# A change to a kernel

A Trainium2 kernel in raw Bass. Each change is traced through the code before it is run; then its result is given, and at the end why.

## The kernel

This version passes the check below. Parts that the changes do not touch are left out, as marked.

~~~python
# ... lines 1 to 4 stand in the diff
I32, U32 = mybir.dt.int32, mybir.dt.uint32
ALU = mybir.AluOpType
ACT = mybir.ActivationFunctionType
AX = mybir.AxisListType
P = 128
B, L, E, H = 128, 64, 128, 16
D = E // H
D1 = D + 1
T = B * L
NT = T // P
GT = 4
NG = NT // GT
GW = GT * P
NE, HID, TOPK = 8, 256, 2
LAGS = 5
NPAIR = NE * (NE - 1) // 2
NPW = 32
NXI = NPAIR
XS = NXI // 2
UNROLL = 8
NX = 8
AHEAD = 5
PACK = 4
W_E = 2 * HID + 2 * E
# ... lines 29 to 34 stand in the diff
HEADS = [(0, 6), (6, 11), (11, 16)]
def need(eng, sem, count):
    if not (isinstance(count, int) and count <= 0):
        eng.wait_ge(sem, count)
def bcast_rows(ap, rows, width):
    return bass.AP(ap.tensor, 0, [[0, rows], [1, width]])
def build(nc, x, ctx_t, ctx_r, wqkv_p, b_all, wo, wq2, wk2, wv2t, wo2, bq2, bk2, bv2, scale, w_router, w_up, w_down,
          tri, stri, ident, iota, dest, walk, place, out):
    with ExitStack() as ctx:
        def sb(name, shape, dt=F32):
            return ctx.enter_context(nc.sbuf_tensor(name, shape, dt))
        def sem(name):
            return ctx.enter_context(nc.semaphore(name))
        def sems(name, n):
            return [sem(f"{name}{i}") for i in range(n)]
        gram_d = nc.dram_tensor("gram_d", (B * L * 2 * L,), F32).ap()
        prob_d = nc.dram_tensor("prob_d", (B * 2 * L,), F32).ap()
        xs_d = nc.dram_tensor("xs_d", (T, ROW), F32).ap()
# ... lines 53 to 56 left out
        wr_s = sb("wr_s", [P, NE])
        w_s = sb("w_s", [P, NE * W_E])
        diag = w_s[:, 0:L * L].rearrange("p (t l) -> p t l", t=L)
        w_up_s = w_s[:].rearrange("p (e w) -> p e w", e=NE)[:, :, 0:2 * HID]
        w_down_s = w_s[:].rearrange("p (e w) -> p e w", e=NE)[:, :, 2 * HID:W_E]
        tri_s, stri_s, id_s = sb("tri_s", [P, P]), sb("stri_s", [P, P]), sb("id_s", [P, P])
        iota_s = sb("iota_s", [P, 160])
        walk_s = sb("walk_s", [P, (NTAB + 1) * NPAIR + 3])
        sums_of = walk_s[:, 0:NTAB * NPAIR].rearrange("p (m c) -> p m c", m=NTAB)
# ... lines 66 to 71 left out
        stri_b, ones_b = sb("stri_b", [P, P], BF16), sb("ones_b", [P, P], BF16)
# ... lines 73 to 80 left out
        X = sb("X", [P, NT, E])
# ... lines 82 to 89 left out
        shared = sb("shared", [P, GT * H * D1 * D])
# ... lines 91 to 106 left out
        top8, top_at, top_f = sb("top8", [P, 8]), sb("top_at", [P, 8], U32), sb("top_f", [P, 8])
        kept = [sb(f"kept{i}", [P, L]) for i in range(2)]
        away, masked, scores = sb("away", [P, L]), sb("masked", [P, L]), sb("scores", [P, L])
        neg_max, prob, prob_sum, prob_r = sb("neg_max", [P, 1]), sb("prob", [P, L]), sb("prob_sum", [P, 1]), sb("prob_r", [P, 1])
# ... lines 111 to 130 stand in the diff
        tile_f, tile_c, off_f = (sb(n, [P, 1]) for n in ("tile_f", "tile_c", "off_f"))
        end_f, far, off_x = (sb(n, [P, 1]) for n in ("end_f", "far", "off_x"))
        wide_f = sb("wide_f", [P, 2 * NPAIR])
# ... lines 134 to 137 left out
        row_u = sb("row_u", [P, NT + NXI], U32)
# ... lines 139 to 141 left out
        live, live_e = sb("live", [P, 2, NT]), sb("live_e", [P, 2, NT])
        item_r, live_x, item_x = sb("item_r", [P, NT, 2]), sb("live_x", [P, NXI]), sb("item_x", [P, NXI])
# ... lines 144 to 149 stand in the diff
        is_tile = [shared[:, SORT + i * NSORT * NT:SORT + (i + 1) * NSORT * NT].rearrange("p (k c) -> p k c", c=NT) for i in range(2)]
        SORT += 2 * NSORT * NT
        is_high = [shared[:, SORT + i * NSORT * NT:SORT + (i + 1) * NSORT * NT].rearrange("p (k c) -> p k c", c=NT) for i in range(2)]
        row_t = shared[:, SORT + 2 * NSORT * NT:SORT + 2 * NSORT * NT + P]
        xg = [shared[:, i * ROW:(i + 1) * ROW] for i in range(NX)]
        yg = [shared[:, NX * ROW + i * E:NX * ROW + (i + 1) * E] for i in range(NX)]
# ... lines 156 to 164 left out
        bank = [ctx.enter_context(nc.psum_tensor(f"bank{i}", [P, 512], F32)) for i in range(8)]
        settled = sem("settled")
        const_in = sem("const_in")
        w_in = sem("w_in")
        bias_ch = sem("bias_ch")
        setup, padded = sem("setup"), sem("padded")
# ... lines 171 to 175 left out
        a_tr, a_xT, a_proj, a_pev, a_f, a_outer = (sem(n) for n in ("a_tr", "a_xT", "a_proj", "a_pev", "a_f", "a_outer"))
        b_run, b_mul, b_red = sem("b_run"), sem("b_mul"), sem("b_red")
        c_den, c_on, c_tr, c_oT, c_y, c_x1, c_st, c_mv, c_ve, c_rs = (
            sem(n) for n in ("c_den", "c_on", "c_tr", "c_oT", "c_y", "c_x1", "c_st", "c_mv", "c_ve", "c_rs"))
        d_xh, d_tr, d_xT, d_k, d_kT, d_q, d_qT, d_gram, d_gd = (
            sem(n) for n in ("d_xh", "d_tr", "d_xT", "d_k", "d_kT", "d_q", "d_qT", "d_gram", "d_gd"))
        gram_out = sems("gram_out", 2)
        diag_in, mean_ch, mean_mm, prob_e = sem("diag_in"), sem("mean_ch"), sem("mean_mm"), sem("prob_e")
        prob_out, circ_0, circ_in = sem("prob_out"), sem("circ_0"), sems("circ_in", 2)
        fold_wide, fold_mm, fold_w, fold_ch = (sem(n) for n in ("fold_wide", "fold_mm", "fold_w", "fold_ch"))
# ... lines 186 to 196 stand in the diff
        o_low, o_tile, o_high, o_mm = (sem(n) for n in ("o_low", "o_tile", "o_high", "o_mm"))
        e_mr, e_s = sem("e_mr"), sem("e_s")
        r_ch, r_mm, r_idx = sem("r_ch"), sem("r_mm"), sem("r_idx")
        x_tr, x_xT, x_up, x_silu, x_h, x_ht, x_hT, x_dn, x_xl, x_y = (
            sem(n) for n in ("x_tr", "x_xT", "x_up", "x_silu", "x_h", "x_ht", "x_hT", "x_dn", "x_xl", "x_y"))
        x_eq, x_gt, x_z, x_acc = sem("x_eq"), sem("x_gt"), sem("x_z"), sem("x_acc")
        xg_in, yg_out = sems("xg_in", NX), sems("yg_out", NX)
# ... lines 204 to 207 left out
        def settle(eng):
            eng.sem_inc(settled, 1)
# ... lines 210 to 222 left out
        def stage(n, i, shift):
            if i is None and not 0 <= n + shift < NG:
                return None
            return grp(n + shift, i)
        def pairs(eng, count, body):
            body(0)
# ... lines 229 to 238 stand in the diff
                return (j, m - XS, m % NX, m // NX) if -XS <= j < NT else None
            return UNROLL * i + j, UNROLL * i + m - XS, m % NX, UNROLL // NX * i + m // NX
# ... lines 241 to 253 left out
        def _(sp):
# ... lines 255 to 303 left out
            def circ_load(g, p, r):
                for h in range(2):
                    src = bass.AP(prob_d.tensor, g * (GT * 2 * 2 * L) + (h * 2 * L + 1), [[1, L], [2 * 2 * L, GT], [1, L]])
                    sp.dma_start(circ[p][h * L:(h + 1) * L, :, h * L:(h + 1) * L], src).then_inc(circ_in[p], 16)
            sp.wait_ge(d_k, NG)
            for g in range(2):
                ctx_load(*grp(g))
            sp.wait_ge(mean_ch, MEAN_STEPS)
            sp.dma_start(bass.AP(prob_d.tensor, 0, [[2 * L, P], [1, 2 * L]]), prob2[:].rearrange("p a l -> p (a l)")
                         ).then_inc(prob_out, 16)
            sp.wait_ge(prob_out, 16)
# ... lines 315 to 336 stand in the diff
            pool.memset(vo3[:], 0.0).then_inc(padded, 1)
            pool.memset(ones3[:], 1.0).then_inc(setup, 1)
            pool.memset(power[:], -0.5).then_inc(setup, 1)
# ... lines 340 to 346 stand in the diff
            pool.memset(used[0][:], 0.0).then_inc(s_used, 1)
            pool.wait_ge(setup, 5)
            def rstd(g, p, stats, seen, ve, ve_sem, rs, rs_sem, mr, mr_sem, nb, nb_sem, normed):
                need(pool, rs_sem, g)
                pool.wait_ge(seen, GT * g + GT)
                settle(pool)
                nc.gpsimd.tensor_scalar(ve[:], stats[p][:, :, 1], 1.0, LN_EPS, ALU.mult, ALU.add).then_inc(ve_sem, 1)
                pool.wait_ge(ve_sem, g + 1)
                need(pool, normed, GT * (g - 1))
                nc.gpsimd.tensor_tensor(rs[p][:], ve[:], power[:], ALU.pow).then_inc(rs_sem, 1)
# ... lines 357 to 391 left out
            def cross_slot(n):
# ... lines 393 to 413 stand in the diff
                need(pool, o_mm, b - 1)
                nc.gpsimd.tensor_tensor(
                    is_high[b % 2], is_tile[b % 2],
                    row_pos[:, b * NSORT:(b + 1) * NSORT].unsqueeze(2).broadcast_to([P, NSORT, NT]), ALU.mult).then_inc(o_high, 1)
            def gather(m):
# ... lines 419 to 425 left out
                nc.gpsimd.indirect_dma_start(xg[q], None, xs_d[:, :], bass.IndirectOffsetOnAxis(ap=rows, axis=0)
                                             ).then_inc(xg_in[q], 16)
            def write_rows(j):
                q = j % NX
                pool.wait_ge(x_y, XS + j + 1)
                settle(pool)
# ... lines 432 to 438 stand in the diff
                gather(m)
# ... lines 440 to 448 left out
        def _(act):
# ... lines 450 to 464 left out
            def norm(g, p, rs, nb, nb_sem, dst, dst_sem):
                act.wait_ge(nb_sem, g + 1)
                for k in range(GT):
                    nc.scalar.activation(dst[:, k, :], X[:, bass.ds(GT * g + k, 1), :].rearrange("p a b -> p (a b)"),
                                         ACT.Identity, bias=nb[p][:, k:k + 1], scale=rs[p][:, k:k + 1]).then_inc(dst_sem, 1)
            def slot(n, i):
# ... lines 471 to 503 left out
                if d:
# ... lines 505 to 507 left out
                    nc.scalar.activation(gd[p][:], bank[6][:, 0:GT * L].rearrange("p (t l) -> p t l", t=GT)
                                         .unsqueeze(2).broadcast_to([P, GT, 2, L]), ACT.Copy).then_inc(d_gd, 1)
            slots(act, slot)
            act.wait_ge(mean_ch, MEAN_EXP)
            nc.scalar.activation(prob[:], scores[:], ACT.Exp, bias=neg_max[:, 0:1]).then_inc(prob_e, 1)
# ... lines 513 to 533 stand in the diff
                if v:
                    g, p, r = v
# ... lines 536 to 543 stand in the diff
                xt, up, ht = (expert_stage(n, i, k) for k in (2, 1, 0))
                if xt:
# ... lines 546 to 549 left out
                    wide = (1 + new) * P
                    nc.scalar.activation(xgT[p][:, 0:wide], bank[0][:, 0:wide], ACT.Copy).then_inc(x_xT, 1)
# ... lines 552 to 557 left out
                if ht:
# ... lines 559 to 563 left out
                    if i is not None or j >= 0:
                        need(act, x_z, j - 1)
                        nc.scalar.activation(xl[p], xg[q][:, 0:E], ACT.Identity, scale=xg[q][:, SLOPE:SLOPE + 1],
                                             bias=xg[q][:, MEAN:MEAN + 1]).then_inc(x_xl, 1)
            expert_slots(act, expert_slot)
        @block.vector
        def _(dve):
# ... lines 571 to 587 left out
            def stats(g, p, st, st_sem, mv, mv_sem, seen, per_group):
                need(dve, mv_sem, GT * g)
                settle(dve)
                for k in range(GT):
                    nc.vector.bn_stats(st[:, k, :], X[:, bass.ds(GT * g + k, 1), :].rearrange("p a b -> p (a b)")
                                       ).then_inc(st_sem, 1)
                dve.wait_ge(st_sem, GT * g + GT)
                need(dve, seen, per_group * (g - 1))
# ... lines 596 to 601 stand in the diff
                for c, (lo, hi) in enumerate(HEADS):
# ... lines 603 to 605 left out
                    nc.vector.tensor_tensor(
                        R[:, lo:hi], bank[2 + c][:, 0:n_h * D1 * D].rearrange("p (h e d) -> p h e d", h=n_h, e=D1),
                        qq.unsqueeze(2).broadcast_to([P, n_h, D1, D]), ALU.mult).then_inc(b_mul, 1)
# ... lines 609 to 651 left out
            dve.wait_ge(w_in, N_W)
            nc.vector.tensor_copy(xs[:, :, DEST:DEST + 1].bitcast(U32), dest_s[:].unsqueeze(2)).then_inc(s_gate, 1)
            nc.vector.tensor_copy(bv2_wide[:], bv2_s[:, 0:1].broadcast_to([P, P])).then_inc(fold_wide, 1)
            nc.vector.tensor_scalar(wr_s[:], wr_s[:], scale_s[:, 0:1], None, ALU.mult).then_inc(setup, 1)
# ... lines 656 to 663 stand in the diff
                def step(ins):
# ... lines 665 to 705 left out
            mean_step(nc.vector.tensor_reduce(prob_sum[:], prob[:], AX.X, ALU.add))
            mean_step(nc.vector.reciprocal(prob_r[:], prob_sum[:]))
            falling = bass.AP(prob[:].tensor, L - 1, [[L, P], [0, 2], [-1, L - 1]])
            mean_step(nc.vector.tensor_scalar(prob2[:, :, 1:L], falling, prob_r[:, 0:1], None, ALU.mult), False)
# ... lines 710 to 786 stand in the diff
                nonlocal n
                n += 1
# ... lines 789 to 796 stand in the diff
            r_step(nc.vector.tensor_scalar(wide_f[:, 0:NPAIR], pair_of, start, None, ALU.mult))
            assert n == START_READY
            r_step(nc.vector.tensor_scalar(at_s[:], at_i[:], 7, None, ALU.arith_shift_right))
            r_step(nc.vector.tensor_copy(tile_f[:], at_s[:]))
# ... lines 801 to 811 stand in the diff
            r_step(nc.vector.tensor_scalar(place_h[:], place_i[:], 7, None, ALU.arith_shift_right))
            r_step(nc.vector.tensor_copy(high[:], place_h[:]))
            r_step(nc.vector.scalar_tensor_tensor(low[:], high[:], -float(P), place_f[:], ALU.mult, ALU.add))
            for b in range(NT // NSORT):
                own = slice(b * NSORT, (b + 1) * NSORT)
                need(dve, o_high, b - 1)
                nc.vector.tensor_tensor(is_tile[b % 2], iota_s[:, 0:NT].unsqueeze(1).broadcast_to([P, NSORT, NT]),
                                        high[:, own].unsqueeze(2).broadcast_to([P, NSORT, NT]), ALU.is_equal).then_inc(o_tile, 1)
# ... lines 820 to 823 left out
            tiles = bank[2][:, 0:NXI]
# ... lines 825 to 846 left out
            wide = NT + PACK + 1
# ... lines 848 to 858 left out
            def expert_slot(n, i):
# ... lines 860 to 889 left out
                if down:
                    j, t, q, r = down
                    p = (n - 1) % 2
                    if i is None and j < 0:
                        for h in range(2):
                            k = 2 * (j + XS) + h
                            at = nc.vector.value_load(tile_i[0:1, k:k + 1], min_val=0, max_val=NT - 1)
# ... lines 897 to 914 left out
        def _(pe):
            def mm(o, l, r, start=True, stop=True):
                return nc.tensor.matmul(o, l, r, start=start, stop=stop, skip_group_check=True)
            def transposes(o, src):
                for k in range(GT):
                    last = nc.tensor.transpose(o[:, k * P:(k + 1) * P], src[:, k, :], id_s[:])
# ... lines 921 to 935 left out
            def slot(n, i):
# ... lines 937 to 959 left out
                if c:
# ... lines 961 to 964 left out
                    for k in range(GT):
                        last = mm(bank[6][:, k * P:(k + 1) * P], oT[:, k * P:(k + 1) * P], wo_s[:], False, k == GT - 1)
# ... lines 967 to 985 left out
                if d:
# ... lines 987 to 992 left out
                    for k in range(GT):
                        for h in range(2):
                            cols = slice(k * P + h * L, k * P + h * L + L)
                            last = mm(bank[6][h * L:h * L + L, k * L:(k + 1) * L], k2T[:, cols], q2T[:, cols])
# ... lines 997 to 1004 left out
            mm(bank[2][:, 0:E], ones3[:], b_o2, True, False)
            mm(bank[2][:, 0:E], bv2_wide[:], wo2_s[:], False, True).then_inc(fold_mm, 1)
            pe.wait_ge(mean_ch, MEAN_READY)
            mm(bank[0][:, 0:L], ones_f[:], mean[:]).then_inc(mean_mm, 1)
            pe.wait_ge(mean_ch, MEAN_READY + 1)
# ... lines 1010 to 1016 stand in the diff
                    need(pe, f_xT, g)
                    for k in range(GT):
                        last = nc.tensor.transpose(bank[3][:, k * P:(k + 1) * P], xs[:, GT * g + k, 0:E], id_s[:])
                    last.then_inc(f_tr, 1)
                if e:
                    g, p, r = e
                    pe.wait_ge(e_u, g + 1)
                    pe.wait_ge(circ_in[p], 32 * r + 32)
                    need(pe, e_x2, g)
# ... lines 1026 to 1041 stand in the diff
                    need(pe, e_u, g)
                    mm(bank[0][:], ones3[:], b_vo, True, False)
                    for k in range(GT):
                        last = mm(bank[0][:, k * P:(k + 1) * P], ct[p][:, k * P:(k + 1) * P], wvo_s[:], False, k == GT - 1)
                    last.then_inc(e_v, 1)
# ... lines 1047 to 1056 stand in the diff
            mm(bank[0][:, 0:NPAIR], ones_f[0:NPAIR, :], wide_f[0:NPAIR, 0:NPAIR]).then_inc(r_mm, 1)
            pe.wait_ge(r_ch, TILE_READY)
            mm(bank[2][:, 0:NXI], ones_f[0:NPAIR, :], wide_f[0:NPAIR, NPAIR:2 * NPAIR]).then_inc(r_mm, 1)
            for b in range(NT // NSORT):
                pe.wait_ge(o_low, b + 1)
                pe.wait_ge(o_high, b + 1)
                for k in range(NSORT):
                    last = mm(bank[1][0:NT, 0:P], is_high[b % 2][:, k, :], is_low[b % 2][:, k, :],
# ... lines 1065 to 1075 left out
            def weights(n, i, shift, h, first, width):
                j = n + shift
                if i is None and j < 0:
                    at = NEW_EXPERT[2 * (j + XS) + h] * W_E + first
# ... lines 1080 to 1083 left out
            def expert_slot(n, i):
                tr, up, ht, down = (expert_stage(n, i, k) for k in (2, 1, 0, -1))
                at = n if i is None else UNROLL * i + n
# ... lines 1087 to 1094 left out
                if tr:
# ... lines 1096 to 1098 left out
                    for h, (qq, rr) in enumerate(new_pair(j) if new else [(q, r)]):
                        pe.wait_ge(xg_in[qq], 16 * rr + 16)
                        last = nc.tensor.transpose(bank[0][:, h * P:(h + 1) * P], xg[qq][:, 0:E], id_s[:])
# ... lines 1102 to 1110 left out
                if ht:
# ... lines 1112 to 1114 left out
                    for k in range(4):
                        last = nc.tensor.transpose(bank[5][:, k * P:(k + 1) * P],
                                                   hid[p][k // 2][:, k % 2 * P:(k % 2 + 1) * P], id_s[:])
                    last.then_inc(x_ht, 1)
                if down:
# ... lines 1120 to 1123 left out
                    for k in range(4):
                        h = k // 2
                        to = h if new else 0
                        last = mm(bank[6 + p][:, to * P:(to + 1) * P], hidT[p][:, k * P:(k + 1) * P],
# ... lines 1128 to 1141 left out
    for last, now in zip(walk, walk[1:]):
# ... lines 1143 to 1149 left out
NEW_EXPERT = [held[h] for held, h in zip(HELD, FRESH)]
# ... lines 1151 to 1156 left out
N_W = 16 * 16
# ... lines 1158 to 1171 left out
    before = np.zeros((NPAIR + 1, NPAIR))
# ... lines 1173 to 1175 left out
        return next((m for m in range(k + 1, NPAIR) if FRESH[m] == h), NPAIR)
# ... lines 1177 to 1179 left out
        last = [before[ends(k - 1, h)] if k else 0 for h in range(2)]
# ... lines 1181 to 1222 left out
~~~

## The check

Each version is built for the chip and then run in the instruction-level simulator with its race detector on. The run must end, and the outputs must be finite and agree with the reference within bounds. A version can fail by a data race, a semaphore race, a deadlock, NaN or inf, wrong values, a read of memory that it has not written, or a refusal by the build. The simulator fills memory that was never written with NaN and refuses most reads of bytes that still belong to an earlier tile. The race detector takes semaphore waits and drains, with what follows from them, as order. Queue order serves between TensorE's matmuls and transposes, except in the row-tile case below; on another engine it does not order a compute instruction's write after an earlier compute instruction's read, whatever the distance. It also counts as data races, when nothing orders them, two engines on one PSUM bank and 32-partition quadrant, reads included; two matmuls from different row tiles of one tiling mode into one bank and quadrant; and two Pool instructions in which different Q7 cores both read or both write the same 16 partitions, the cores being counted from each operand's start partition. A wait on an engine's compute instruction covers its earlier compute instructions. Most reads of SBUF or PSUM bytes last written under another tensor's name are refused, padding included.

## Change 1, to the kernel above

~~~diff
--- before.py
+++ after.py
@@ -1,4 +1,5 @@
 from contextlib import ExitStack
+import math
 import concourse.bass as bass
 from concourse import mybir
 F32, BF16 = mybir.dt.float32, mybir.dt.bfloat16
@@ -29,6 +30,10 @@
 ROW = E + 7
 DEST, EXPERT, GATE, SLOPE, MEAN = E, E + 1, E + 3, E + 5, E + 6
 NTAB = 4
+BATCHES = [(0, 4), (4, 4), (8, 4), (12, 3), (15, 1)]
+NB = len(BATCHES)
+MAXB = max(ng for _, ng in BATCHES) * GT
+SEL_SCORED, SEL_GAP, SEL_PICKED = 6, 9, 15
 NSORT = 8
 LN_EPS, ATT_EPS, RMS_EPS = 1e-5, 1e-6, 1e-6
 DIAG_PARTS = [(0, 8), (8, 14), (14, 16)]
@@ -111,20 +116,17 @@
         prob2 = sb("prob2", [P, 2, L])
         circ = [sb(f"circ{i}", [P, GT, P]) for i in range(2)]
         u = [sb(f"u{i}", [P, GT, E]) for i in range(2)]
-        st_e, mv_e = sb("st_e", [P, GT, 6]), [sb(f"mv_e{i}", [P, GT, 2]) for i in range(2)]
-        vv_e = [sb(f"vv_e{i}", [P, 2 * GT]) for i in range(2)]
-        rs_e = [sb(f"rs_e{i}", [P, 2 * GT]) for i in range(2)]
-        vr_e, mr_e, power2 = sb("vr_e", [P, GT]), sb("mr_e", [P, GT]), sb("power2", [P, 2 * GT])
-        nb_e = [sb(f"nb_e{i}", [P, GT]) for i in range(2)]
+        st_e, mv_e = sb("st_e", [P, GT, 6]), sb("mv_e", [P, NT, 2])
+        vv_e, rs_e = sb("vv_e", [P, 2, NT]), sb("rs_e", [P, 2, NT])
+        vr_e, mr_e, nb_e, power2 = sb("vr_e", [P, NT]), sb("mr_e", [P, NT]), sb("nb_e", [P, NT]), sb("power2", [P, 2, GT])
         xs = sb("xs", [P, NT, ROW])
         xrT = sb("xrT", [P, GW])
-        best, best_at = sb("best", [P, GT, 8]), sb("best_at", [P, GT, 8], U32)
-        chosen = sb("chosen", [P, GT, TOPK, NE])
-        either = sb("either", [P, GT, 2, NE])
-        picked = sb("picked", [P, NG, GT + 1, NPW], BF16)
-        gap, gap_e, gap_s = sb("gap", [P, GT]), sb("gap_e", [P, GT]), sb("gap_s", [P, GT])
+        rev = sb("rev", [P, NE])
+        picked = sb("picked", [P, NT, NPW], BF16)
+        top, first = sb("top", [P, TOPK, NT]), sb("first", [P, TOPK, NT])
+        gap, gap_e, gap_s = (sb(n, [P, NT]) for n in ("gap", "gap_e", "gap_s"))
         used = [sb(f"used{i}", [P, NPAIR]) for i in range(2)]
-        pos, mine, rank = sb("pos", [P, GT, NPAIR]), sb("mine", [P, GT, NPAIR]), sb("rank", [P, NT])
+        rank = sb("rank", [P, NT])
         zero = sb("zero", [P, 1])
         cnt_m, sums = sb("cnt_m", [P, NTAB, NPAIR]), sb("sums", [P, NTAB])
         at_i, at_s = sb("at_i", [P, 1], I32), sb("at_s", [P, 1], I32)
@@ -144,6 +146,16 @@
         e_pad = sb("e_pad", [P, 1 + NT + 2 * PACK])
         pack = [sb(f"pack{i}", [P, NT + PACK + 1]) for i in range(2)]
         pack_i = sb("pack_i", [P, NT + PACK + 1], I32)
+        class Selection:
+            def __init__(self, p):
+                def tile(at, width):
+                    first_col = (p * (7 * NE + 2 * NPAIR) + at) * MAXB
+                    return shared[:, first_col:first_col + width * MAXB].rearrange("p (m w) -> p m w", m=MAXB)
+                self.equal, self.cand, self.masked = (tile(i * NE, NE) for i in range(3))
+                self.chosen = [tile((3 + i) * NE, NE) for i in range(TOPK)]
+                self.either = tile(5 * NE, 2 * NE).rearrange("p m (c e) -> p m c e", c=2)
+                self.pos, self.mine = tile(7 * NE, NPAIR), tile(7 * NE + NPAIR, NPAIR)
+        selection = [Selection(p) for p in range(2)]
         pair_row = shared[:, 0:NT * NPAIR].rearrange("p (t c) -> p t c", c=NPAIR)
         is_low = [shared[:, i * NSORT * P:(i + 1) * NSORT * P].rearrange("p (k c) -> p k c", c=P) for i in range(2)]
         SORT = 2 * NSORT * P
@@ -186,11 +198,10 @@
         e_v, e_u, e_y, e_x2, e_st, e_mv, e_ve, e_rs = (
             sem(n) for n in ("e_v", "e_u", "e_y", "e_x2", "e_st", "e_mv", "e_ve", "e_rs"))
         e_root, e_nb, e_vr, e_ms = sem("e_root"), sem("e_nb"), sem("e_vr"), sem("e_ms")
-        f_xr, f_tr, f_xT, f_sc, f_max, f_at, f_top = (
-            sem(n) for n in ("f_xr", "f_tr", "f_xT", "f_sc", "f_max", "f_at", "f_top"))
-        s_pick, s_gap, s_exp, s_cnt, s_pos, s_used, s_mine, s_slot, s_go = (
-            sem(n) for n in ("s_pick", "s_gap", "s_exp", "s_cnt", "s_pos", "s_used", "s_mine", "s_slot", "s_go"))
-        s_hot, s_either = sem("s_hot"), sem("s_either")
+        f_xr, f_tr, f_xT, f_sc = (sem(n) for n in ("f_xr", "f_tr", "f_xT", "f_sc"))
+        f_sel = sems("f_sel", 2)
+        s_exp, s_cnt, s_pos, s_used, s_mine, s_slot, s_go = (
+            sem(n) for n in ("s_exp", "s_cnt", "s_pos", "s_used", "s_mine", "s_slot", "s_go"))
         s_gate, s_ready = sem("s_gate"), sem("s_ready")
         xs_out = sem("xs_out")
         cleared, made, w_scaled = sem("cleared"), sem("made"), sem("w_scaled")
@@ -229,10 +240,15 @@
             with eng.Fori(1, count) as i:
                 body(i)
         def cross_slots(slot):
-            for n in range(-1, NG + 3):
+            for n in range(-1, NG + 6):
                 slot(n)
         def cross_stage(n, shift):
             return grp(n + shift) if 0 <= n + shift < NG else None
+        def batch_stage(n, shift):
+            for b, (g, ng) in enumerate(BATCHES):
+                if g + ng - 1 == n + shift:
+                    return b, GT * g, GT * ng
+            return None
         def expert_stage(n, i, shift):
             j, m = n + shift, NXI + n + shift
             if i is None:
@@ -315,22 +331,28 @@
             sp.wait_ge(circ_0, 2)
             for g in range(2):
                 circ_load(*grp(g))
-            for dst, src in ((w_up_s, w_up), (w_down_s, w_down)):
-                sp.dma_start(dst, src).then_inc(w_in, 16)
-            def row_store(g):
-                sp.wait_ge(f_xr, GT * g + GT)
-                sp.wait_ge(s_gate, 2 * g + 3)
-                sp.dma_start(bass.AP(xs_d.tensor, g * GT * P * ROW, [[ROW, P], [P * ROW, GT], [1, ROW]]),
-                             xs[:, GT * g:GT * g + GT, :]).then_inc(xs_out, 16)
+            def row_store(b, t, m):
+                sp.wait_ge(f_xr, t + m)
+                sp.wait_ge(e_ms, 2 * b + 2)
+                sp.wait_ge(s_gate, 2 * b + 3)
+                sp.dma_start(bass.AP(xs_d.tensor, t * P * ROW, [[ROW, P], [P * ROW, m], [1, ROW]]),
+                             xs[:, t:t + m, :]).then_inc(xs_out, 16)
             for g in range(NG - 2):
                 sp.wait_ge(e_v, g + 1)
                 ctx_load(*grp(g + 2))
                 sp.wait_ge(e_y, g + 1)
                 circ_load(*grp(g + 2))
-                if g >= 3:
-                    row_store(g - 3)
-            for g in range(NG - 5, NG):
-                row_store(g)
+                if g < NE // 2:
+                    own = slice(2 * g, 2 * g + 2)
+                    sp.dma_start(w_up_s[:, own], w_up[:, own]).then_inc(w_in, 16)
+                    sp.dma_start(w_down_s[:, own], w_down[:, own]).then_inc(w_in, 16)
+                b = batch_stage(g, -6)
+                if b:
+                    row_store(*b)
+            for g in range(NG - 2, NG + 6):
+                b = batch_stage(g, -6)
+                if b:
+                    row_store(*b)
         @block.gpsimd
         def _(pool):
             pool.memset(bias3[:], 0.0).then_inc(padded, 1)
@@ -340,7 +362,6 @@
             for k in range(2):
                 pool.memset(v9[k][:], 1.0).then_inc(setup, 1)
             pool.memset(ones_f[:], 1.0).then_inc(setup, 1)
-            pool.memset(picked[:], 0.0).then_inc(made, 1)
             pool.memset(e_pad[:], 0.0).then_inc(made, 1)
             pool.memset(zero[:], 0.0).then_inc(made, 1)
             pool.memset(power2[:], -0.5).then_inc(made, 1)
@@ -393,21 +414,18 @@
                 e = cross_stage(n, 0)
                 if e:
                     g, p, r = e
+                    own = slice(GT * g, GT * g + GT)
                     pool.wait_ge(e_mv, GT * g + GT)
-                    need(pool, e_vr, g - 1)
-                    nc.gpsimd.tensor_scalar(vv_e[p][:, 0:GT], mv_e[p][:, :, 1], 1.0 + RMS_EPS, LN_EPS * RMS_EPS, ALU.mult, ALU.add
+                    nc.gpsimd.tensor_scalar(vv_e[:, 0, own], mv_e[:, own, 1], 1.0 + RMS_EPS, LN_EPS * RMS_EPS, ALU.mult, ALU.add
                                             ).then_inc(e_ve, 1)
-                    nc.gpsimd.tensor_scalar(vv_e[p][:, GT:2 * GT], mv_e[p][:, :, 1], 1.0, LN_EPS, ALU.mult, ALU.add
+                    nc.gpsimd.tensor_scalar(vv_e[:, 1, own], mv_e[:, own, 1], 1.0, LN_EPS, ALU.mult, ALU.add
                                             ).then_inc(e_ve, 1)
                     pool.wait_ge(e_ve, 2 * g + 2)
-                    need(pool, f_xr, GT * (g - 1))
-                    need(pool, e_ms, 2 * (g - 1))
-                    nc.gpsimd.tensor_tensor(rs_e[p][:], vv_e[p][:], power2[:], ALU.pow).then_inc(e_rs, 1)
+                    nc.gpsimd.tensor_tensor(rs_e[:, :, own], vv_e[:, :, own], power2[:], ALU.pow).then_inc(e_rs, 1)
                     pool.wait_ge(e_rs, g + 1)
-                    need(pool, e_nb, g)
-                    nc.gpsimd.tensor_tensor(mr_e[:], mv_e[p][:, :, 0], rs_e[p][:, 0:GT], ALU.mult).then_inc(e_mr, 1)
+                    nc.gpsimd.tensor_tensor(mr_e[:, own], mv_e[:, own, 0], rs_e[:, 0, own], ALU.mult).then_inc(e_mr, 1)
                     pool.wait_ge(e_mr, g + 1)
-                    nc.gpsimd.tensor_scalar(nb_e[p][:], mr_e[:], -1.0, None, ALU.mult).then_inc(e_nb, 1)
+                    nc.gpsimd.tensor_scalar(nb_e[:, own], mr_e[:, own], -1.0, None, ALU.mult).then_inc(e_nb, 1)
             cross_slots(cross_slot)
             for b in range(NT // NSORT):
                 pool.wait_ge(o_tile, b + 1)
@@ -432,7 +450,7 @@
                 nc.gpsimd.indirect_dma_start(
                     out[:, :], bass.IndirectOffsetOnAxis(ap=xg[(NXI + j) % NX][:, DEST:DEST + 1].bitcast(U32), axis=0),
                     yg[q], None).then_inc(yg_out[q], 16)
-            pool.wait_ge(xs_out, 16 * NG)
+            pool.wait_ge(xs_out, 16 * NB)
             pool.wait_ge(r_idx, 1)
             settle(pool)
             for m in range(NXI):
@@ -513,21 +531,24 @@
             act.wait_ge(fold_mm, 1)
             nc.scalar.activation(wvo_s[:], bank[1][:, 0:E], ACT.Copy).then_inc(fold_w, 1)
             def cross_slot(n):
-                v, m, f, s = (cross_stage(n, k) for k in (1, -1, -2, -3))
+                v, m, f, s = cross_stage(n, 1), cross_stage(n, -1), cross_stage(n, -2), batch_stage(n, -5)
                 if f:
                     g = f[0]
                     act.wait_ge(f_tr, g + 1)
                     need(act, f_sc, g)
                     nc.scalar.activation(xrT[:], bank[3][:], ACT.Copy).then_inc(f_xT, 1)
                 if s:
-                    act.wait_ge(s_gap, s[0] + 1)
-                    need(act, s_gate, 2 * s[0] + 1)
-                    nc.scalar.activation(gap_e[:], gap[:], ACT.Exp).then_inc(s_exp, 1)
+                    b, t, w = s
+                    act.wait_ge(f_sel[b % 2], SEL_PICKED * (b // 2) + SEL_GAP)
+                    nc.scalar.activation(gap_e[:, t:t + w], gap[:, t:t + w], ACT.Exp).then_inc(s_exp, 1)
                 if m:
                     g, p, r = m
-                    norm(g, p, rs_e, nb_e, e_nb, xs[:, GT * g:GT * g + GT, 0:E], f_xr)
+                    act.wait_ge(e_nb, g + 1)
+                    for t in range(GT * g, GT * g + GT):
+                        nc.scalar.activation(xs[:, t, 0:E], X[:, t, :], ACT.Identity, bias=nb_e[:, t:t + 1],
+                                             scale=rs_e[:, 0, t:t + 1]).then_inc(f_xr, 1)
                     if g == 0:
-                        act.wait_ge(made, 3)
+                        act.wait_ge(made, 2)
                     act.wait_ge(f_xr, GT * g + GT)
                     nc.scalar.activation(X[:, GT * g:GT * g + GT, :].rearrange("p t e -> p (t e)"),
                                          zero[:, 0:1].broadcast_to([P, GW]), ACT.Copy).then_inc(cleared, 1)
@@ -536,8 +557,8 @@
                     act.wait_ge(e_v, g + 1)
                     need(act, e_y, g - 1)
                     nc.scalar.activation(u[p][:].rearrange("p t e -> p (t e)"), bank[0][:], ACT.Copy).then_inc(e_u, 1)
-                if n == 4:
-                    act.wait_ge(w_in, N_W + 32)
+                if n == 6:
+                    act.wait_ge(w_in, N_W + 16 * NE)
                     nc.scalar.activation(w_up_s, w_up_s, ACT.Copy, scale=scale_s[:, 0:1]).then_inc(w_scaled, 1)
             cross_slots(cross_slot)
             def expert_slot(n, i):
@@ -596,6 +617,13 @@
                 settle(dve)
                 for k in range(GT):
                     nc.vector.bn_aggr(mv[p][:, k, :], st[:, k, :]).then_inc(mv_sem, 1)
+            def stats_e(g):
+                need(dve, e_mv, GT * g)
+                for k in range(GT):
+                    nc.vector.bn_stats(st_e[:, k, :], X[:, GT * g + k, :]).then_inc(e_st, 1)
+                dve.wait_ge(e_st, GT * g + GT)
+                for k in range(GT):
+                    nc.vector.bn_aggr(mv_e[:, GT * g + k, :], st_e[:, k, :]).then_inc(e_mv, 1)
             def times_q(g, p, r, k):
                 t = GT * g + k
                 need(dve, b_red, t)
@@ -656,8 +684,10 @@
             nc.vector.tensor_copy(stri_b[:], stri_s[:]).then_inc(setup, 1)
             nc.vector.tensor_copy(select[:, 0:NT], id_s[:, 0:NT]).then_inc(setup, 1)
             nc.vector.tensor_copy(ones_b[:], ones_f[:]).then_inc(setup, 1)
+            nc.vector.tensor_scalar(rev[:], iota_s[:, 0:NE], -1.0, float(NE), ALU.mult, ALU.add).then_inc(setup, 1)
+            dve.wait_ge(setup, 10)
             dve.wait_ge(s_used, 1)
-            dve.wait_ge(made, 4)
+            dve.wait_ge(made, 3)
             def split_fold():
                 dve.wait_ge(fold_mm, 1)
                 n = 0
@@ -710,77 +740,98 @@
             mean_step(nc.vector.tensor_scalar(prob2[:, :, 0:1], prob[:, 0:1].unsqueeze(1).broadcast_to([P, 2, 1]),
                                               prob_r[:, 0:1], None, ALU.mult), False)
             assert n == MEAN_STEPS
-            def slots_of_rows(g, p, r):
-                dve.wait_ge(s_cnt, g + 1)
-                nc.vector.tensor_tensor(pos[:], bank[5][:, 0:GT * NPAIR].rearrange("p (t c) -> p t c", t=GT),
-                                        used[p][:].unsqueeze(1).broadcast_to([P, GT, NPAIR]), ALU.add).then_inc(s_pos, 1)
-                nc.vector.tensor_tensor(used[1 - p][:], used[p][:], bank[5][:, GT * NPAIR:(GT + 1) * NPAIR], ALU.add
+            def tiles(ap, m, w):
+                return ap.unsqueeze(1).broadcast_to([P, m, w])
+            def each(ap, m, w):
+                return ap.unsqueeze(2).broadcast_to([P, m, w])
+            def first_choice(b, t, m):
+                at, chain, sel = SEL_PICKED * (b // 2), f_sel[b % 2], selection[b % 2]
+                own = slice(t, t + m)
+                sc = bank[4 + 2 * (b % 2)][:, 0:m * NE].rearrange("p (m e) -> p m e", e=NE)
+                dve.wait_ge(f_sc, (t + m) // GT)
+                nc.vector.tensor_reduce(top[:, 0, own], sc, AX.X, ALU.max).then_inc(chain, 1)
+                dve.wait_ge(chain, at + 1)
+                nc.vector.tensor_tensor(sel.equal[:, 0:m], sc, each(top[:, 0, own], m, NE), ALU.is_equal).then_inc(chain, 1)
+                dve.wait_ge(chain, at + 2)
+                nc.vector.tensor_tensor(sel.cand[:, 0:m], sel.equal[:, 0:m], tiles(rev[:], m, NE), ALU.mult).then_inc(chain, 1)
+                dve.wait_ge(chain, at + 3)
+                nc.vector.tensor_reduce(first[:, 0, own], sel.cand[:, 0:m], AX.X, ALU.max).then_inc(chain, 1)
+                dve.wait_ge(chain, at + 4)
+                nc.vector.tensor_tensor(sel.chosen[0][:, 0:m], tiles(rev[:], m, NE), each(first[:, 0, own], m, NE), ALU.is_equal
+                                        ).then_inc(chain, 1)
+            def second_choice(b, t, m):
+                at, chain, sel = SEL_PICKED * (b // 2), f_sel[b % 2], selection[b % 2]
+                own = slice(t, t + m)
+                sc = bank[4 + 2 * (b % 2)][:, 0:m * NE].rearrange("p (m e) -> p m e", e=NE)
+                dve.wait_ge(chain, at + 5)
+                nc.vector.scalar_tensor_tensor(sel.masked[:, 0:m], sel.chosen[0][:, 0:m], -3e38, sc, ALU.mult, ALU.add).then_inc(chain, 1)
+                dve.wait_ge(chain, at + SEL_SCORED)
+                nc.vector.tensor_reduce(top[:, 1, own], sel.masked[:, 0:m], AX.X, ALU.max).then_inc(chain, 1)
+                dve.wait_ge(chain, at + 7)
+                nc.vector.tensor_tensor(sel.equal[:, 0:m], sel.masked[:, 0:m], each(top[:, 1, own], m, NE), ALU.is_equal).then_inc(chain, 1)
+                nc.vector.tensor_tensor(gap[:, own], top[:, 1, own], top[:, 0, own], ALU.subtract).then_inc(chain, 1)
+                dve.wait_ge(chain, at + 8)
+                nc.vector.tensor_tensor(sel.cand[:, 0:m], sel.equal[:, 0:m], tiles(rev[:], m, NE), ALU.mult).then_inc(chain, 1)
+                dve.wait_ge(chain, at + 10)
+                nc.vector.tensor_reduce(first[:, 1, own], sel.cand[:, 0:m], AX.X, ALU.max).then_inc(chain, 1)
+                dve.wait_ge(chain, at + 11)
+                nc.vector.tensor_tensor(sel.chosen[1][:, 0:m], tiles(rev[:], m, NE), each(first[:, 1, own], m, NE), ALU.is_equal
+                                        ).then_inc(chain, 1)
+            def pairs_of_rows(b, t, m):
+                at, chain, sel = SEL_PICKED * (b // 2), f_sel[b % 2], selection[b % 2]
+                own = slice(t, t + m)
+                nc.vector.tensor_scalar(xs[:, own, EXPERT:EXPERT + TOPK], first[:, :, own].rearrange("p c m -> p m c"),
+                                        -1.0, float(NE), ALU.mult, ALU.add).then_inc(chain, 1)
+                dve.wait_ge(chain, at + 12)
+                nc.vector.tensor_tensor(sel.either[:, 0:m], sel.chosen[0][:, 0:m].unsqueeze(2).broadcast_to([P, m, 2, NE]),
+                                        sel.chosen[1][:, 0:m].unsqueeze(2).broadcast_to([P, m, 2, NE]), ALU.add).then_inc(chain, 1)
+                g, ng = t // GT, m // GT
+                dve.wait_ge(e_rs, g + ng)
+                nc.vector.tensor_tensor(vr_e[:, own], vv_e[:, 0, own], rs_e[:, 0, own], ALU.mult).then_inc(e_vr, 1)
+                dve.wait_ge(chain, at + 14)
+                other = bass.AP(sel.either.tensor, sel.either.offset + 1, [list(sel.either.ap[0]), [2 * NE, m], [1, NPW // NE], [1, NE]])
+                nc.vector.tensor_tensor(
+                    picked[:, own, :].rearrange("p t (d e) -> p t d e", e=NE),
+                    sel.either[:, 0:m, 0, :].unsqueeze(2).broadcast_to([P, m, NPW // NE, NE]), other, ALU.mult).then_inc(chain, 1)
+                dve.wait_ge(e_vr, b + 1)
+                nc.vector.scalar_tensor_tensor(xs[:, own, SLOPE], rs_e[:, 1, own], 1.0, vr_e[:, own], ALU.add, ALU.mult
+                                               ).then_inc(e_ms, 1)
+                nc.vector.tensor_copy(xs[:, own, MEAN], mv_e[:, own, 0]).then_inc(e_ms, 1)
+            def slots_of_rows(b, t, m):
+                own = slice(t, t + m)
+                p = b % 2
+                sel = selection[p]
+                counts = bank[5 + 2 * p]
+                dve.wait_ge(s_cnt, b + 1)
+                dve.wait_ge(s_used, b + 1)
+                nc.vector.tensor_tensor(sel.pos[:, 0:m], counts[:, 0:m * NPAIR].rearrange("p (t c) -> p t c", t=m),
+                                        tiles(used[p][:], m, NPAIR), ALU.add).then_inc(s_pos, 1)
+                nc.vector.tensor_tensor(used[1 - p][:], used[p][:], counts[:, m * NPAIR:(m + 1) * NPAIR], ALU.add
                                         ).then_inc(s_used, 1)
-                dve.wait_ge(s_exp, g + 1)
-                nc.vector.tensor_scalar(gap_s[:], gap_e[:], 1.0, None, ALU.add).then_inc(s_go, 1)
-                dve.wait_ge(s_pos, g + 1)
-                nc.vector.tensor_tensor(mine[:], picked[:, g, 0:GT, 0:NPAIR], pos[:], ALU.mult).then_inc(s_mine, 1)
-                gates = xs[:, GT * g:GT * g + GT, GATE:GATE + TOPK]
-                dve.wait_ge(s_go, g + 1)
-                nc.vector.reciprocal(gates[:, :, 0], gap_s[:]).then_inc(s_gate, 1)
-                dve.wait_ge(s_mine, g + 1)
-                nc.vector.tensor_reduce(rank[:, GT * g:GT * g + GT], mine[:], AX.X, ALU.add).then_inc(s_slot, 1)
-                dve.wait_ge(s_gate, 2 * g + 2)
-                nc.vector.tensor_tensor(gates[:, :, 1], gap_e[:], gates[:, :, 0], ALU.mult).then_inc(s_gate, 1)
-            def scales(g, p, r):
-                dve.wait_ge(e_rs, g + 1)
-                need(dve, e_ms, 2 * g)
-                nc.vector.tensor_tensor(vr_e[:], vv_e[p][:, 0:GT], rs_e[p][:, 0:GT], ALU.mult).then_inc(e_vr, 1)
-                dve.wait_ge(e_vr, g + 1)
-                nc.vector.scalar_tensor_tensor(xs[:, GT * g:GT * g + GT, SLOPE], rs_e[p][:, GT:2 * GT], 1.0, vr_e[:],
-                                               ALU.add, ALU.mult).then_inc(e_ms, 1)
-                nc.vector.tensor_copy(xs[:, GT * g:GT * g + GT, MEAN], mv_e[p][:, :, 0]).then_inc(e_ms, 1)
-            def best_experts(g, p, r):
-                dve.wait_ge(f_sc, g + 1)
-                need(dve, s_gap, g)
-                settle(dve)
-                for k in range(GT):
-                    nc.vector.max(best[:, k, :], bank[4][:, k * NE:(k + 1) * NE]).then_inc(f_max, 1)
-                dve.wait_ge(f_max, GT * g + GT)
-                need(dve, f_top, g)
-                settle(dve)
-                for k in range(GT):
-                    nc.vector.max_index(best_at[:, k, :], best[:, k, :], bank[4][:, k * NE:(k + 1) * NE]).then_inc(f_at, 1)
-                need(dve, s_exp, g)
-                nc.vector.tensor_tensor(gap[:], best[:, :, 1], best[:, :, 0], ALU.subtract).then_inc(s_gap, 1)
-                dve.wait_ge(f_at, GT * g + GT)
-                top = xs[:, GT * g:GT * g + GT, EXPERT:EXPERT + TOPK]
-                nc.vector.tensor_copy(top, best_at[:, :, 0:TOPK]).then_inc(f_top, 1)
-                dve.wait_ge(f_top, g + 1)
-                nc.vector.tensor_tensor(
-                    chosen[:], iota_s[:, 0:NE].unsqueeze(1).unsqueeze(1).broadcast_to([P, GT, TOPK, NE]),
-                    top.unsqueeze(3).broadcast_to([P, GT, TOPK, NE]), ALU.is_equal).then_inc(s_hot, 1)
-                dve.wait_ge(s_hot, g + 1)
-                nc.vector.tensor_tensor(either[:], chosen[:, :, 0, :].unsqueeze(2).broadcast_to([P, GT, 2, NE]),
-                                        chosen[:, :, 1, :].unsqueeze(2).broadcast_to([P, GT, 2, NE]), ALU.add).then_inc(s_either, 1)
-                dve.wait_ge(s_either, g + 1)
-                wide = GT * 2 * NE
-                other = bass.AP(either[:].tensor, 1, [[wide, P], [2 * NE, GT], [1, NPW // NE], [1, NE]])
-                nc.vector.tensor_tensor(
-                    picked[:, g, 0:GT, :].rearrange("p t (d e) -> p t d e", e=NE),
-                    either[:, :, 0, :].unsqueeze(2).broadcast_to([P, GT, NPW // NE, NE]), other, ALU.mult).then_inc(s_pick, 1)
+                dve.wait_ge(s_exp, b + 1)
+                nc.vector.tensor_scalar(gap_s[:, own], gap_e[:, own], 1.0, None, ALU.add).then_inc(s_go, 1)
+                dve.wait_ge(s_pos, b + 1)
+                nc.vector.tensor_tensor(sel.mine[:, 0:m], picked[:, own, 0:NPAIR], sel.pos[:, 0:m], ALU.mult).then_inc(s_mine, 1)
+                gates = xs[:, own, GATE:GATE + TOPK]
+                dve.wait_ge(s_go, b + 1)
+                nc.vector.reciprocal(gates[:, :, 0], gap_s[:, own]).then_inc(s_gate, 1)
+                dve.wait_ge(s_mine, b + 1)
+                nc.vector.tensor_reduce(rank[:, own], sel.mine[:, 0:m], AX.X, ALU.add).then_inc(s_slot, 1)
+                dve.wait_ge(s_gate, 2 * b + 2)
+                nc.vector.tensor_tensor(gates[:, :, 1], gap_e[:, own], gates[:, :, 0], ALU.mult).then_inc(s_gate, 1)
             def cross_slot(n):
-                e, m, s = (cross_stage(n, k) for k in (0, -1, -3))
-                if s:
-                    best_experts(*s)
+                e = cross_stage(n, 0)
+                for shift, part in ((-6, slots_of_rows), (-5, pairs_of_rows), (-4, second_choice), (-3, first_choice)):
+                    b = batch_stage(n, shift)
+                    if b:
+                        part(*b)
                 if e:
                     g, p, r = e
                     dve.wait_ge(e_y, g + 1)
                     xx = X[:, GT * g:GT * g + GT, :]
                     nc.vector.tensor_tensor(xx, xx, bank[2][:].rearrange("p (t e) -> p t e", t=GT), ALU.add).then_inc(e_x2, 1)
-                if s:
-                    slots_of_rows(*s)
-                if e:
-                    g, p, r = e
                     dve.wait_ge(e_x2, g + 1)
-                    stats(g, p, st_e, e_st, mv_e, e_mv, e_nb, 1)
-                if m:
-                    scales(*m)
+                    stats_e(g)
             cross_slots(cross_slot)
             n = 0
             def r_step(ins, wait=True):
@@ -789,8 +840,8 @@
                 ins.then_inc(r_ch, 1)
                 if wait:
                     dve.wait_ge(r_ch, n)
-            dve.wait_ge(s_used, NG + 1)
-            r_step(nc.vector.tensor_tensor(cnt_m[:], sums_of, used[NG % 2][:].unsqueeze(1).broadcast_to([P, NTAB, NPAIR]), ALU.mult))
+            dve.wait_ge(s_used, NB + 1)
+            r_step(nc.vector.tensor_tensor(cnt_m[:], sums_of, used[NB % 2][:].unsqueeze(1).broadcast_to([P, NTAB, NPAIR]), ALU.mult))
             r_step(nc.vector.tensor_reduce(sums[:], cnt_m[:], AX.X, ALU.add))
             start, end_a, end_b, end_x = (sums[:, j:j + 1] for j in range(NTAB))
             r_step(nc.vector.tensor_copy(at_i[:], start), False)
@@ -801,11 +852,10 @@
             r_step(nc.vector.tensor_scalar(tile_c[:], tile_f[:], float(NT - 1), None, ALU.min))
             r_step(nc.vector.tensor_scalar(wide_f[:, NPAIR:2 * NPAIR], id_s[:, 0:NXI], tile_c[:, 0:1], None, ALU.mult))
             assert n == TILE_READY
-            dve.wait_ge(s_slot, NG)
+            dve.wait_ge(s_slot, NB)
             dve.wait_ge(r_mm, 1)
             r_step(nc.vector.tensor_tensor(
-                pair_row.rearrange("p (g t) c -> p g t c", g=NG), picked[:, :, 0:GT, 0:NPAIR],
-                bank[0][:, 0:NPAIR].unsqueeze(1).unsqueeze(1).broadcast_to([P, NG, GT, NPAIR]), ALU.mult))
+                pair_row, picked[:, :, 0:NPAIR], bank[0][:, 0:NPAIR].unsqueeze(1).broadcast_to([P, NT, NPAIR]), ALU.mult))
             r_step(nc.vector.tensor_reduce(base[:], pair_row, AX.X, ALU.add))
             r_step(nc.vector.tensor_tensor(place_f[:], rank[:], base[:], ALU.add))
             r_step(nc.vector.tensor_copy(place_i[:], place_f[:]))
@@ -1010,7 +1060,7 @@
             pe.wait_ge(fold_w, 1)
             pe.wait_ge(fold_ch, 9)
             def cross_slot(n):
-                v, e, f, s = (cross_stage(n, k) for k in (1, 0, -2, -3))
+                v, e, f, s = cross_stage(n, 1), cross_stage(n, 0), cross_stage(n, -2), batch_stage(n, -5)
                 if f:
                     g, p, r = f
                     pe.wait_ge(f_xr, GT * g + GT)
@@ -1026,16 +1076,6 @@
                     for k in range(GT):
                         last = mm(bank[2][:, k * P:(k + 1) * P], circ[p][:, k, :], u[p][:, k, :])
                     last.then_inc(e_y, 1)
-                if s:
-                    g, p, r = s
-                    pe.wait_ge(s_pick, g + 1)
-                    need(pe, s_used, g + 1)
-                    need(pe, s_pos, g)
-                    mm(bank[5][:, 0:(GT + 1) * NPAIR], stri_b[:], picked[:, g, :, 0:NPAIR], True, False)
-                    for k in range(GT):
-                        last = mm(bank[5][:, (k + 1) * NPAIR:(GT + 1) * NPAIR], ones_b[:],
-                                  picked[:, g, k:k + 1, 0:NPAIR].broadcast_to([P, GT - k, NPAIR]), False, k == GT - 1)
-                    last.then_inc(s_cnt, 1)
                 if v:
                     g, p, r = v
                     pe.wait_ge(ct_in[p], 16 * (NG // 2 + 1) + 16 * r)
@@ -1047,10 +1087,22 @@
                 if f:
                     g, p, r = f
                     pe.wait_ge(f_xT, g + 1)
-                    need(pe, f_at, GT * g)
+                    b, at = next((b, GT * (g - gb)) for b, (gb, ng) in enumerate(BATCHES) if gb <= g < gb + ng)
+                    if at == 0:
+                        need(pe, f_sel[b % 2], SEL_PICKED * (b // 2 - 1) + SEL_SCORED)
                     for k in range(GT):
-                        last = mm(bank[4][:, k * NE:(k + 1) * NE], xrT[:, k * P:(k + 1) * P], wr_s[:])
+                        last = mm(bank[4 + 2 * (b % 2)][:, (at + k) * NE:(at + k + 1) * NE], xrT[:, k * P:(k + 1) * P], wr_s[:])
                     last.then_inc(f_sc, 1)
+                if s:
+                    b, t, m = s
+                    counts = bank[5 + 2 * (b % 2)]
+                    pe.wait_ge(f_sel[b % 2], SEL_PICKED * (b // 2) + SEL_PICKED)
+                    need(pe, s_used, b)
+                    mm(counts[:, 0:m * NPAIR], stri_b[:], picked[:, t:t + m, 0:NPAIR], True, False)
+                    for k in range(m):
+                        last = mm(counts[:, (k + 1) * NPAIR:(m + 1) * NPAIR], ones_b[:],
+                                  picked[:, t + k:t + k + 1, 0:NPAIR].broadcast_to([P, m - k, NPAIR]), False, k == m - 1)
+                    last.then_inc(s_cnt, 1)
             pe.wait_ge(setup, 9)
             cross_slots(cross_slot)
             pe.wait_ge(r_ch, START_READY)
~~~

### Trace

1. Hunks in order.
 - Constants: BATCHES of 16, 16, 16, 12 and 4 tiles; NB=5, MAXB=16.
 - SBUF: mv_e, vv_e, rs_e, vr_e, mr_e, nb_e, gap*, top and first become whole-NT buffers. picked loses its zero padding tile. rev is new. pos, mine, chosen and either move into `shared`.
 - Semaphores: the f_sel pair replaces f_max, f_at, f_top, s_pick, s_gap, s_hot and s_either.
 - Helpers: cross_slots runs n=-1..21; batch_stage is new.
 - SP: w_up and w_down go in 8 DMAs, with one row_store per batch.
 - Pool: one memset on `made` fewer; statistics by slice.
 - ACT: Exp per batch, the norm inlined, `made` 2, w_in target changed.
 - DVE: stats_e, rev, and four batch parts.
 - PE: scores in banks 4/6, counts in banks 5/7.

2. Schedule. Batches end at groups 3, 7, 11, 14, 15. first_choice runs at n=6,10,14,17,18; second_choice at 7,11,15,18,19; pairs_of_rows at 8,12,16,19,20; slots_of_rows at 9,13,17,20,21. `range(-1, NG + 6)` ends at 21, so the last part runs. In SP, `batch_stage(g, -6)` fires at g=9 and 13 in the loop, then at 17, 20, 21. That gives five stores, matching `16 * NB`.

3. Does the f_sel count match the waits? first_choice increments 5 times (top, equal, cand, first, chosen0). second_choice gives masked 6, top 7, equal 8, gap 9, cand 10, first 11, chosen1 12. pairs_of_rows gives EXPERT 13, either 14, picked 15. SEL_SCORED=6, SEL_GAP=9 and SEL_PICKED=15 agree. Batches 0, 2, 4 use f_sel[0] from 0, 15, 30. Batch 4 starts at n=18, after batch 2 ended at n=16, so no increments mix.

4. DVE hazards inside the chain. The Trainium skill (VectorE page) says the drain does not make a same-engine read-after-write safe, so each read needs a wait. masked reads chosen0 after at+5. equal is rewritten after at+7, past the cand read at 3. cand is rewritten after at+8, past the reduce at 4. gap reads top after at+7. EXPERT reads first after at+11, either reads chosen1 after at+12, picked reads either after at+14. Batch 2 rewrites equal after a wait for 16, past all of batch 0's chain.

5. Selection space. Each half is (56+56)*16=1792 columns, both 3584, and `shared` has 4*16*9*8=4608. either sits at 40..56, pos at 56..84, mine at 84..112 (times 16). `other` reaches element 1+3+7=11 of 16, inside the doubled row. pair_row covers columns 0..1792 and is written after `dve.wait_ge(s_slot, NB)`, which follows every selection[0] read. Earlier users of `shared` were mainly GpSimd's outer products, before the mean chain; the lines that order them are left out.

6. Count matmuls. Batch 0 has m=16. The first matmul writes columns 0..448 with start. k=0 then writes 28..476 without start. Columns 448..476 were never in the first matmul; do they accumulate onto NaN or stale data? The Trainium skill (PSUM page) says first_mm clears the bits of the whole bank on the quadrants written, and a later matmul overwrites where a bit is clear. So 448..476 is overwritten at k=0 and added to for k=1..15. 476 fits in 512. The missing zero tile is not needed. For m=4 the last group is 112..140, by the same rule.

7. Banks 5/7 reuse. PE needs `s_used` >= b. The memset gives 1 and slots_of_rows(b-2) brings it to b, so both DVE reads of that bank have finished. Batch 2 needs 2 (batch 0 done), batch 4 needs 4 (batch 2 done).

8. Banks 4/6 reuse. Batch 2's first group g=8 needs f_sel[0] >= 6, after batch 0's last read of the scores. g=12 needs f_sel[1] >= 6; g=15 needs f_sel[0] >= 21, which is batch 2's masked. Reads wait for f_sc at 4, 8, 12, 15, 16, so PE has finished that bank. Each score matmul's start clears bits, not earlier data. Former readers of bank 6 (ACT gd, DVE) precede mean_ch, which PE awaited.

9. used ping-pong. `dve.wait_ge(s_used, b + 1)` orders the previous update before both the read of used[p] and the overwrite of used[1-p]. Batch 4 writes used[1], and `used[NB % 2]` is used[1]. pos is reused two batches later, after s_used of the batch between. mine is rewritten after s_pos b+1, which also covers the old reduce.

10. Pool and scale path. Slices are written once, so the removed WAR waits have no target. rs_e is read by DVE after e_rs >= g+ng. mv_e's mean is read there too, ordered through Pool's e_mv wait. power2 [P,2,4] matches vv_e[:, :, own]; its memset reaches pow through DVE's `made` 3 and then e_mv. `made` now counts e_pad, zero, power2; ACT's 2 covers zero. ACT's bias and scale follow e_nb. ACT's clearing of X follows bn_stats through e_mv and e_nb.

11. The setup semaphore. Pool adds 5 and DVE now adds 5, yet PE waits for 9. Could Pool 4 plus DVE 5 meet it? Pool's own `wait_ge(setup, 5)` already requires DVE's additions to be ordered after Pool's five, or the earlier version would race there. So the ninth is always ones_b, and rev is the tenth; DVE awaits 10 itself. The ordering lines are left out.

12. Weights. N_W + 16*8 = N_W+128, and four trips of two DMAs give 128. ACT waits for all of it at n=6; the SP trips need only e_v and e_y up to 4. The diag bytes are overwritten after e_v 1, past the mean phase. The slice `w_up[:, own]` fits the shape the former DMA used for its destination; the input's definition is unseen.

13. Row store. s_gate starts at 1, batch b ends at 2b+3. That last increment follows EXPERT, SLOPE and MEAN on DVE; e_ms and f_xr are awaited too. All 135 columns have writers.

14. Deadlock? PE n=8 counting needs DVE n=8's pairs_of_rows, which needs Pool group 3 only. DVE n=9 needs s_cnt 1 and ACT's Exp at n=8, which needs DVE n=7. SP blocks at g=9 on DVE n=9 only after issuing circ 11. PE g=15 scoring at n=17 needs DVE n=15. No cycle appears.

15. Values and names. rev is 8-e, so the max picks the lowest tied index, and EXPERT = 8-first. `tiles` is later rebound to `bank[2]`, but cross_slots has already run. Every DVE instruction has at most one PSUM tensor. SBUF grows by about 4160-2000-1024 = 1136 bytes; the total cannot be formed.

16. No fault was found. The riskiest access is the count group outside the start matmul's columns, closed by the bank-wide clear of `mm(counts[:, 0:m * NPAIR], ..., True, False)`. Residual risk lies in unseen waits on setup, made or w_in, and in the space total. The forecast is a pass.

Verdict before the run: it passes the check (chance of passing: 83 in 100).

### Result

The version passed the check. It also gave the right result on a Trainium2 chip.

## Why change 1 passed

A near version failed with a data race:

~~~text
RaceCondition: Single-core race (core 0)
READ(shared) without proper synchronization with prior op WRITE(shared) which is DVE instruction #855, but this READ is only synchronized with DVE instructions through #854.
Prior Instruction I-4691 : DVE TensorTensor wait:S[f_sel0]>=34 out=[dt.float32@shared_set+384:[[4608, 128], [1, 32]]] in=[dt.float32@rev_set:[[8, 128], [0, 4], [1, 8]], dt.float32@first_set+60:[[128, 128], [1, 4], [0, 8]]] op=AluOpType.is_equal  update:S[f_sel0]++1
[cut]
~~~

From that version to this one (the hunks that bear on the fault; 2 others are left out):

~~~diff
--- before.py
+++ after.py
@@ -147,10 +147,14 @@
         pack = [sb(f"pack{i}", [P, NT + PACK + 1]) for i in range(2)]
         pack_i = sb("pack_i", [P, NT + PACK + 1], I32)
-        def select_tile(at, *dims):
-            return shared[:, at * MAXB:(at + math.prod(dims)) * MAXB].rearrange("p (m w) -> p m w", m=MAXB)
-        equal, cand, masked_s = (select_tile(i * NE, NE) for i in range(3))
-        chosen = [select_tile((3 + i) * NE, NE) for i in range(TOPK)]
-        either = select_tile(5 * NE, 2 * NE).rearrange("p m (c e) -> p m c e", c=2)
-        pos, mine = select_tile(7 * NE, NPAIR), select_tile(7 * NE + NPAIR, NPAIR)
+        class Selection:
+            def __init__(self, p):
+                def tile(at, width):
+                    first_col = (p * (7 * NE + 2 * NPAIR) + at) * MAXB
+                    return shared[:, first_col:first_col + width * MAXB].rearrange("p (m w) -> p m w", m=MAXB)
+                self.equal, self.cand, self.masked = (tile(i * NE, NE) for i in range(3))
+                self.chosen = [tile((3 + i) * NE, NE) for i in range(TOPK)]
+                self.either = tile(5 * NE, 2 * NE).rearrange("p m (c e) -> p m c e", c=2)
+                self.pos, self.mine = tile(7 * NE, NPAIR), tile(7 * NE + NPAIR, NPAIR)
+        selection = [Selection(p) for p in range(2)]
         pair_row = shared[:, 0:NT * NPAIR].rearrange("p (t c) -> p t c", c=NPAIR)
         is_low = [shared[:, i * NSORT * P:(i + 1) * NSORT * P].rearrange("p (k c) -> p k c", c=P) for i in range(2)]
@@ -742,5 +746,5 @@
                 return ap.unsqueeze(2).broadcast_to([P, m, w])
             def first_choice(b, t, m):
-                at, chain = SEL_PICKED * (b // 2), f_sel[b % 2]
+                at, chain, sel = SEL_PICKED * (b // 2), f_sel[b % 2], selection[b % 2]
                 own = slice(t, t + m)
                 sc = bank[4 + 2 * (b % 2)][:, 0:m * NE].rearrange("p (m e) -> p m e", e=NE)
@@ -748,46 +752,46 @@
                 nc.vector.tensor_reduce(top[:, 0, own], sc, AX.X, ALU.max).then_inc(chain, 1)
                 dve.wait_ge(chain, at + 1)
-                nc.vector.tensor_tensor(equal[:, 0:m], sc, each(top[:, 0, own], m, NE), ALU.is_equal).then_inc(chain, 1)
+                nc.vector.tensor_tensor(sel.equal[:, 0:m], sc, each(top[:, 0, own], m, NE), ALU.is_equal).then_inc(chain, 1)
                 dve.wait_ge(chain, at + 2)
-                nc.vector.tensor_tensor(cand[:, 0:m], equal[:, 0:m], tiles(rev[:], m, NE), ALU.mult).then_inc(chain, 1)
+                nc.vector.tensor_tensor(sel.cand[:, 0:m], sel.equal[:, 0:m], tiles(rev[:], m, NE), ALU.mult).then_inc(chain, 1)
                 dve.wait_ge(chain, at + 3)
-                nc.vector.tensor_reduce(first[:, 0, own], cand[:, 0:m], AX.X, ALU.max).then_inc(chain, 1)
+                nc.vector.tensor_reduce(first[:, 0, own], sel.cand[:, 0:m], AX.X, ALU.max).then_inc(chain, 1)
                 dve.wait_ge(chain, at + 4)
-                nc.vector.tensor_tensor(chosen[0][:, 0:m], tiles(rev[:], m, NE), each(first[:, 0, own], m, NE), ALU.is_equal
+                nc.vector.tensor_tensor(sel.chosen[0][:, 0:m], tiles(rev[:], m, NE), each(first[:, 0, own], m, NE), ALU.is_equal
                                         ).then_inc(chain, 1)
             def second_choice(b, t, m):
-                at, chain = SEL_PICKED * (b // 2), f_sel[b % 2]
+                at, chain, sel = SEL_PICKED * (b // 2), f_sel[b % 2], selection[b % 2]
                 own = slice(t, t + m)
                 sc = bank[4 + 2 * (b % 2)][:, 0:m * NE].rearrange("p (m e) -> p m e", e=NE)
                 dve.wait_ge(chain, at + 5)
-                nc.vector.scalar_tensor_tensor(masked_s[:, 0:m], chosen[0][:, 0:m], -3e38, sc, ALU.mult, ALU.add).then_inc(chain, 1)
+                nc.vector.scalar_tensor_tensor(sel.masked[:, 0:m], sel.chosen[0][:, 0:m], -3e38, sc, ALU.mult, ALU.add).then_inc(chain, 1)
                 dve.wait_ge(chain, at + SEL_SCORED)
-                nc.vector.tensor_reduce(top[:, 1, own], masked_s[:, 0:m], AX.X, ALU.max).then_inc(chain, 1)
+                nc.vector.tensor_reduce(top[:, 1, own], sel.masked[:, 0:m], AX.X, ALU.max).then_inc(chain, 1)
                 dve.wait_ge(chain, at + 7)
-                nc.vector.tensor_tensor(equal[:, 0:m], masked_s[:, 0:m], each(top[:, 1, own], m, NE), ALU.is_equal).then_inc(chain, 1)
+                nc.vector.tensor_tensor(sel.equal[:, 0:m], sel.masked[:, 0:m], each(top[:, 1, own], m, NE), ALU.is_equal).then_inc(chain, 1)
                 nc.vector.tensor_tensor(gap[:, own], top[:, 1, own], top[:, 0, own], ALU.subtract).then_inc(chain, 1)
                 dve.wait_ge(chain, at + 8)
-                nc.vector.tensor_tensor(cand[:, 0:m], equal[:, 0:m], tiles(rev[:], m, NE), ALU.mult).then_inc(chain, 1)
+                nc.vector.tensor_tensor(sel.cand[:, 0:m], sel.equal[:, 0:m], tiles(rev[:], m, NE), ALU.mult).then_inc(chain, 1)
                 dve.wait_ge(chain, at + 10)
-                nc.vector.tensor_reduce(first[:, 1, own], cand[:, 0:m], AX.X, ALU.max).then_inc(chain, 1)
+                nc.vector.tensor_reduce(first[:, 1, own], sel.cand[:, 0:m], AX.X, ALU.max).then_inc(chain, 1)
                 dve.wait_ge(chain, at + 11)
-                nc.vector.tensor_tensor(chosen[1][:, 0:m], tiles(rev[:], m, NE), each(first[:, 1, own], m, NE), ALU.is_equal
+                nc.vector.tensor_tensor(sel.chosen[1][:, 0:m], tiles(rev[:], m, NE), each(first[:, 1, own], m, NE), ALU.is_equal
                                         ).then_inc(chain, 1)
             def pairs_of_rows(b, t, m):
-                at, chain = SEL_PICKED * (b // 2), f_sel[b % 2]
+                at, chain, sel = SEL_PICKED * (b // 2), f_sel[b % 2], selection[b % 2]
                 own = slice(t, t + m)
                 nc.vector.tensor_scalar(xs[:, own, EXPERT:EXPERT + TOPK], first[:, :, own].rearrange("p c m -> p m c"),
                                         -1.0, float(NE), ALU.mult, ALU.add).then_inc(chain, 1)
                 dve.wait_ge(chain, at + 12)
-                nc.vector.tensor_tensor(either[:, 0:m], chosen[0][:, 0:m].unsqueeze(2).broadcast_to([P, m, 2, NE]),
-                                        chosen[1][:, 0:m].unsqueeze(2).broadcast_to([P, m, 2, NE]), ALU.add).then_inc(chain, 1)
+                nc.vector.tensor_tensor(sel.either[:, 0:m], sel.chosen[0][:, 0:m].unsqueeze(2).broadcast_to([P, m, 2, NE]),
+                                        sel.chosen[1][:, 0:m].unsqueeze(2).broadcast_to([P, m, 2, NE]), ALU.add).then_inc(chain, 1)
                 g, ng = t // GT, m // GT
                 dve.wait_ge(e_rs, g + ng)
                 nc.vector.tensor_tensor(vr_e[:, own], vv_e[:, 0, own], rs_e[:, 0, own], ALU.mult).then_inc(e_vr, 1)
                 dve.wait_ge(chain, at + 14)
-                other = bass.AP(either.tensor, either.offset + 1, [list(either.ap[0]), [2 * NE, m], [1, NPW // NE], [1, NE]])
+                other = bass.AP(sel.either.tensor, sel.either.offset + 1, [list(sel.either.ap[0]), [2 * NE, m], [1, NPW // NE], [1, NE]])
                 nc.vector.tensor_tensor(
                     picked[:, own, :].rearrange("p t (d e) -> p t d e", e=NE),
-                    either[:, 0:m, 0, :].unsqueeze(2).broadcast_to([P, m, NPW // NE, NE]), other, ALU.mult).then_inc(chain, 1)
+                    sel.either[:, 0:m, 0, :].unsqueeze(2).broadcast_to([P, m, NPW // NE, NE]), other, ALU.mult).then_inc(chain, 1)
                 dve.wait_ge(e_vr, b + 1)
                 nc.vector.scalar_tensor_tensor(xs[:, own, SLOPE], rs_e[:, 1, own], 1.0, vr_e[:, own], ALU.add, ALU.mult
~~~

The tightest place is the end of the batch pipeline. Batches 3 and 4 end at groups 14 and 15, so at n=18 the vector engine runs second_choice(3) and then first_choice(4), and at n=19 pairs_of_rows(3), which still reads `chosen[0]`.

The near version had one scratch set. The message names the write: wait `f_sel0`>=34 (30+4), output shared+384 (24*16), 32 elements (4 tiles of 8). That is batch 4's `chosen[0]`. The cut message does not name the reader. It is likely batch 3's `either` addition, whose `dve.wait_ge(chain, at + 12)` is on f_sel[1] and says nothing of f_sel[0]'s 35th increment. A wait there alone would still leave batch 3 reading batch 4's choice.

Here `first_col = (p * (7 * NE + 2 * NPAIR) + at) * MAXB` puts odd batches 1792 columns higher, so batch 3's `chosen[0]` starts at 2176. The two sets together end at column 3584 of 4608. Batches of one parity do not overlap: slots_of_rows(2) is at n=17, first_choice(4) at n=18.

The deciding rule, that a VectorE read of bytes an earlier VectorE instruction wrote needs a wait or an explicit drain, is in the check's text and the message; the VectorE skill page adds that the drain after each op does not make such a read safe.

The trace in hindsight. The forecast was right. Steps 2, 3 and 5 hold the needed facts: the n=17 to 20 schedule, one semaphore per parity, disjoint halves of 1792 columns. None joins them: the trace never says that batches 3 and 4 interleave, and step 4 tests only reuse within one parity.

Step 14 is false in "which needs Pool group 3 only": pairs_of_rows also waits on its chain (`at + 12`, `at + 14`) and on e_vr; the absence of a cycle stands.

Step 11 is a guess: Pool's `wait_ge(setup, 5)` does not by itself order the vector additions, and the trace argues from the earlier pass. Steps 5 and 12 also lean on left-out lines. The pass settles setup, made, w_in and the space total for the checker; the separate chip run gave the right result.

To carry over. When a loop is batched with unequal batch sizes, write out which stages of neighbouring batches interleave at the short tail, and check that scratch live across stages is separate for each batch in flight, and that each wait on its semaphore counts that batch's own steps.
